# A change to a kernel

A Trainium2 kernel in raw Bass. Each change is traced through the code before it is run; then its result is given, and at the end why.

## The inputs

From the reference program:

~~~python
kernel_name = 'mk_xattn_seq_d2_seqx_r4_e4fad8'
~~~

The reference program's inputs, by name, type and shape:

~~~text
x: float32 [4, 512, 320]
ctx_2048: float32 [4, 512, 512]
fside_S_0: float32 [512]
L0_xattn_Wq: float32 [320, 320]
L0_xattn_Wk: float32 [320, 512]
L0_xattn_Wv: float32 [320, 512]
L0_xattn_Wk_ip: float32 [320, 512]
L0_xattn_Wv_ip: float32 [320, 512]
L0_xattn_Wo: float32 [320, 320]
L0_xattn_bo: float32 [320]
L1_xattn_W_q: float32 [320, 320]
L1_xattn_W_k: float32 [512, 320]
L1_xattn_W_v: float32 [512, 320]
L1_xattn_W_k_ip: float32 [512, 320]
L1_xattn_W_v_ip: float32 [512, 320]
L1_xattn_W_out: float32 [320, 320]
L1_xattn_b_out: float32 [320]
~~~

## The kernel

This version passes the check below. Parts that the changes do not touch are left out, as marked.

~~~python
from contextlib import ExitStack
import concourse.bass as bass
from concourse import mybir
ACT = mybir.ActivationFunctionType
ALU = mybir.AluOpType
AX = mybir.AxisListType
F32 = mybir.dt.float32
F32R = mybir.dt.float32r
P = 128
BATCH, S, C, E, T = 4, 512, 320, 512, 512
HEADS, D = 20, 16
TEXT0 = 77
IPN = 4
TEXT1 = T - IPN
SCALE = float(D) ** -0.5
SEM_SCALE = 0.5
EPS = 1e-12
SC = S // P
TB = T // P
EB = E // P
CB = [P, P, C - 2 * P]
CBN = len(CB)
PART = D
SCORE_ROWS = 3 * PART
FULL_ROWS = 2 * SCORE_ROWS
SHIFT_ROW = FULL_ROWS
SHIFT_ROWS = 2
ALL_ROWS = SHIFT_ROW + SHIFT_ROWS
SLOTS = 4
TURNS = HEADS // SLOTS
SLOT_LOADS = 16
SHIFTS = SHIFT_ROWS * 16
ROW_PARTS = {"q": (0, 0, 1), "k": (0, 1, 0)}
ROW_TARGETS = {"q": ((0, 1), (2,)), "k": ((0, 2), (1,))}
STORES = CBN * 2 * 16
FIRST_LOADS = 2 * 3 * 16
HEAD_LOADS = (TURNS - 1) * SLOT_LOADS
V0W = 2 * (D + 1)
V0S = 2 * V0W
GA = T - P
GV = GA + D
GW = GV + D
GN = TEXT1 - P
OUT1 = 24
A1, V1, NA, NB = 0, IPN, IPN + D, IPN + D + 1
HO = IPN + 2 * D
SZW = IPN + 1
NEXT = (
    [(name, m, "D") for m in range(CBN) for name in ("k0", "q0")]
    + [("v0t", 0, "A")]
    + [("v0i", t, "A") for t in range(TB)]
)
JOBS = (
    [("k1", m, "D") for m in range(CBN)]
    + [("tr0", m, "A") for m in range(CBN)]
    + [("x1", m, "D") for m in range(CBN)]
    + [("q1", m, "D") for m in range(CBN)]
# ... lines 58 to 64 left out
LATE = [("g", i) for i in range(TB)] + [("v1", t) for t in range(TB)] + [("ipn", 0), ("vip", 0)]
BETWEEN = [("v0t", 0)] + [("v0i", t) for t in range(TB)] + [("tr1", m) for m in range(CBN)] + [("y", m) for m in range(CBN)]
JOB = {(name, m): k for k, (name, m, _) in enumerate(JOBS)}
FIRST_NEXT = JOB["k0", 0]
FREED_BY = [e for _, _, e in JOBS]
BEFORE = {e: [x for _, _, x in NEXT].count(e) for e in "AD"}
PER_B = {e: FREED_BY.count(e) for e in "AD"}
HIGHS = [(name, m) for name in ("k1", "q1") for m in range(CBN)] + [(name, m) for m in range(CBN) for name in ("k0", "q0")]
FIRST = "first"
RING = 4
RING_NEXT = {("k0", 0): 2, ("q0", 0): 3, ("k0", 1): 0, ("q0", 1): 1, ("k0", 2): 2, ("q0", 2): 3}
RING_BEFORE = {("k0", 2): ("k0", 0), ("q0", 2): ("q0", 0)}
WEIGHTS = 16 * (4 + 6 + 2 * CBN + 1)
CREDIT = 8
CREDIT1 = 2 * CREDIT
def build(nc, xT, ctxT, mask, wq0, wk0, wv0, wki0, wvi0, wo0, bo0, wq1, wk1, wv1, wki1, wvi1, wo1, bo1, outT):
    with ExitStack() as ctx:
        def sb(name, shape, dt=F32):
            return ctx.enter_context(nc.sbuf_tensor(name, shape, dt))
        def sem(name):
            return ctx.enter_context(nc.semaphore(name))
        scratch_of = [nc.dram_tensor(f"parts{l}", [3, TURNS, D, SLOTS, 2, S], F32, kind="Internal").ap() for l in range(2)]
        scratch = {f"{n}{l}": scratch_of[l][:, :, :, :, i, :] for l in range(2) for i, n in enumerate("qk")}
        vip_dram = nc.dram_tensor("vip_rows", [IPN, C], F32, kind="Internal").ap()
        w_small = {n: sb(f"w_{n}", [P, CBN, C]) for n in ("q0", "o0", "q1", "o1")}
        w_big = {n: sb(f"w_{n}", [P, EB, C]) for n in ("k0", "v0", "ki0", "vi0", "k1", "v1", "ki1", "vi1")}
        bias_o = [sb(f"bias_o{l}", [P, CBN]) for l in range(2)]
        mask_sb = sb("mask_sb", [P, SC])
        ctx_sb = sb("ctx_sb", [P, EB, T])
# ... lines 94 to 99 left out
        v0_sb = sb("v0_sb", [P, 1 + TB, HEADS, D])
# ... lines 101 to 103 left out
        gram_low = sb("gram_low", [P, TB, GA], F32R)
        ip_sq = sb("ip_sq", [P, EB, IPN])
        v0_slot = [sb(f"v0_slot{p}", [P, TB, V0S], F32R) for p in range(2)]
        vip = sb("vip", [IPN, C])
        vip_rep = sb("vip_rep", [P, IPN, C])
        slots = sb("slots", [ALL_ROWS, SLOTS, 2, S], F32R)
        q_slots, k_slots = slots[:, :, 0, :], slots[:, :, 1, :]
# ... lines 111 to 113 left out
        probsT_high = [sb(f"probsT_high{p}", [P, TB, S], F32R) for p in range(2)]
        probsT_low = [sb(f"probsT_low{p}", [P, TB, S], F32R) for p in range(2)]
        probs = [sb(f"probs{p}", [P, SC, S]) for p in range(2)]
        half_high = sb("half_high", [P, SC, P], F32R)
        exp_bias = [sb(f"exp_bias{p}", [P, SC]) for p in range(2)]
        sz = [sb(f"sz{p}", [P, SC, SZW]) for p in range(2)]
        head_out = [sb(f"head_out{p}", [P, SC, HO + 2]) for p in range(2)]
# ... lines 121 to 133 left out
        ip_norm2 = sb("ip_norm2", [P, IPN])
        rip = sb("rip", [P, IPN])
        fused = sb("fused", [P, nd, IPN])
        wide = [probs[i][:, :, :].rearrange("p c s -> p (c s)")[:, 0:nd * D].rearrange("p (n d) -> p n d", d=D)
                for i in range(2)]
        halves = {"k": [t[:, 0:CBN, :] for t in probsT_high], "q": [t[:, 0:CBN, :] for t in probsT_low]}
        parts = {n: halves[n[0]] for n in scratch}
        parts["q1"] = [x_sb[:, :, :].bitcast(F32R),
                       out_all[:, 0:CBN * S].rearrange("p (k s) -> p k s", k=CBN).bitcast(F32R)]
        ps_s = ctx.enter_context(nc.psum_tensor("ps_s", [P, 2, 512], F32))
        ps_t = ctx.enter_context(nc.psum_tensor("ps_t", [P, 2, 512], F32))
        ps_w = [ctx.enter_context(nc.psum_tensor(f"ps_w{i}", [P, 512], F32)) for i in range(2)]
        ps_b = ctx.enter_context(nc.psum_tensor("ps_b", [P, 512], F32))
        ps_m = ctx.enter_context(nc.psum_tensor("ps_m", [P, 512], F32))
        ring = [ps_s[:, 0, :], ps_s[:, 1, :], ps_t[:, 0, :], ps_t[:, 1, :]]
        late_ring = [ps_w[0][:, :], ps_w[1][:, :], ps_b[:, :]]
        late = {job: late_ring[i % len(late_ring)] for i, job in enumerate(LATE)}
        late.update({job: late_ring[i % len(late_ring)] for i, job in enumerate(BETWEEN)})
        weights0_in = {n: sem(f"weights0_in_{n}") for n in "kqv"}
        weights_in = sem("weights_in")
        filled, built = sem("filled"), sem("built")
        ident_r_in = sem("ident_r_in")
# ... lines 156 to 158 left out
        job_done = sem("job_done")
        freed = {"A": sem("freed_by_act"), "D": sem("freed_by_dve")}
        high_in = sem("high_in")
        ip_sq_in = sem("ip_sq_in")
        stored = {n: sem(f"stored_{n}") for n in scratch}
        vip_stored, vip_rep_in = sem("vip_stored"), sem("vip_rep_in")
# ... lines 165 to 178 left out
        half_high_in, less_half = sem("half_high_in"), sem("less_half")
# ... lines 180 to 197 left out
        def left_out(b, k):
            return b == BATCH - 1 if isinstance(b, int) and k > FIRST_NEXT else False
        def jobs_done(b, k):
            if b is FIRST:
                return k - FIRST_NEXT
            return len(JOBS) * b + k + (0 if left_out(b, k) else len(NEXT))
        def freed_value(b, e, k):
            if b is FIRST:
                return CREDIT + FREED_BY[FIRST_NEXT:k].count(e)
            return PER_B[e] * b + CREDIT + FREED_BY[:k].count(e) + (0 if left_out(b, k) else BEFORE[e])
        def wait_freed(eng, b, name, m):
            k = JOB[name, m]
            e = FREED_BY[k]
            eng.wait_ge(freed[e], freed_value(b, e, k + 1))
        def wait_job(eng, b, name, m):
            eng.wait_ge(job_done, jobs_done(b, JOB[name, m] + 1))
        def bank(name, m):
            if (name, m) in late:
                return late[name, m]
            return ring[RING_NEXT[name, m] if (name, m) in RING_NEXT else JOB[name, m] % RING]
        def run_batches(eng, batch):
            for b in range(BATCH):
                batch(b, b < BATCH - 1)
        def fill0(step, batch, b=FIRST):
            step(batch, -2, SLOTS - 2, -1, False, False, True, True, b)
            step(batch, -1, SLOTS - 1, -1, False, True, True, True, b)
        def rows_loaded(eng, b, k, turn):
            eng.wait_ge(rows_in[k % SLOTS], SHIFTS * (TURNS * b + turn + k // SLOTS + 1))
        def run_heads0(step, eng, b):
            for turn in range(TURNS - 1):
                for k in range(SLOTS):
                    step(b, SLOTS * turn + k, k, turn, True, True, True, True)
            for k in range(SLOTS):
                step(b, HEADS - SLOTS + k, k, TURNS - 1, True, k < SLOTS - 1, k < SLOTS - 2, k < SLOTS - 3)
        def run_heads(step, eng, b, after_first=None):
            step(b, -2, SLOTS - 2, -1, False, False, True)
            step(b, -1, SLOTS - 1, -1, False, True, True)
            if after_first:
                after_first()
            for turn in range(TURNS - 1):
                for k in range(SLOTS):
                    step(b, SLOTS * turn + k, k, turn, True, True, True)
            for k in range(SLOTS):
                step(b, HEADS - SLOTS + k, k, TURNS - 1, True, k < SLOTS - 1, k < SLOTS - 2)
        def load_ctx(eng, batch):
            eng.dma_start(ctx_sb[:, :, :], ctxT[batch, :, :].rearrange("(k p) t -> p k t", p=P)).then_inc(ctx_in, 16)
        def load_x(eng, batch):
            eng.dma_start(x_sb[:, 0:2, :], xT[batch, 0:2 * P, :].rearrange("(k p) s -> p k s", p=P)).then_inc(x_in, 16)
            eng.dma_start(x_sb[0:CB[2], 2, :], xT[batch, 2 * P:C, :]).then_inc(x_in, 16)
        block = ctx.enter_context(nc.Block())
        @block.sync
        def _(sp):
            def load_big(n, src, there):
                sp.dma_start(w_big[n][:, :, :], src.rearrange("(k p) n -> p k n", p=P)).then_inc(there, 16)
            def load_small(n, src, there):
                sp.dma_start(w_small[n][:, 0:2, :], src[0:2 * P, :].rearrange("(k p) n -> p k n", p=P)).then_inc(there, 16)
                sp.dma_start(w_small[n][0:CB[2], 2, :], src[2 * P:C, :]).then_inc(there, 16)
            load_ctx(sp, 0)
            load_big("k0", wk0, weights0_in["k"])
            load_big("ki0", wki0, weights0_in["k"])
            load_x(sp, 0)
            load_small("q0", wq0, weights0_in["q"])
            load_big("v0", wv0, weights0_in["v"])
            load_big("vi0", wvi0, weights0_in["v"])
            sp.wait_ge(ip_shift_in, 1)
            sp.dma_start(k_slots[ALL_ROWS - 1:ALL_ROWS, :, :].bitcast(F32),
                         ip_shift[:, :].unsqueeze(1).to_broadcast([1, SLOTS, T])).then_inc(k_rows_in, 16)
# ... lines 265 to 271 left out
            def load_biases():
                for l, src in ((0, bo0), (1, bo1)):
                    for m in range(CBN):
                        sp.dma_start(bias_o[l][0:CB[m], m:m + 1], src[m * P:m * P + CB[m], :]).then_inc(weights_in, 16)
                sp.dma_start(mask_sb[:, :], mask).then_inc(weights_in, 16)
            def store(name, m):
                rows = scratch[name].rearrange("i g d k s -> (g d k) i s")[P * m:P * m + CB[m], :, :]
                for part, at in enumerate(ROW_TARGETS[name[0]]):
                    src = parts[name][part].bitcast(F32)[0:CB[m], m, :]
                    dst = rows[:, at[0]:at[-1] + 1:max(at[-1] - at[0], 1), :]
                    sp.dma_start(dst, src.unsqueeze(1).to_broadcast([CB[m], len(at), S])).then_inc(stored[name], 16)
            def first_heads(l, name):
                of_all = q_slots if name[0] == "q" else k_slots
                for i, part in enumerate(ROW_PARTS[name[0]]):
                    sp.dma_start(of_all[i:SCORE_ROWS:3, :, :].bitcast(F32),
                                 parts[name][part].bitcast(F32)[0:D * SLOTS, 0, :]).then_inc(first_in[l], 16)
# ... lines 288 to 292 left out
            def split_and_loaded(b, batch, l, names):
# ... lines 294 to 296 left out
                    if m == 0:
                        first_heads(l, name)
                    store(name, m)
                if l == 0:
                    shift(batch, 0, 0)
                    shift(batch, 1, 1)
                for name in names:
                    sp.wait_ge(stored[name], STORES * (batch + 1))
                sp.sem_inc(passed, 1)
                for turn in range(TURNS - 1):
                    for k in range(SLOTS):
# ... lines 308 to 315 left out
            def shift(b, n, k):
                sp.wait_ge(max_half, 2 * (HEADS * b + n + 1) + CREDIT)
                for r in range(SHIFT_ROWS):
                    sp.dma_start(q_slots[SHIFT_ROW + r:SHIFT_ROW + r + 1, k, :].bitcast(F32),
                                 row_max[0][k % 2][:, r, :].bitcast(F32)).then_inc(rows_in[k], 16)
# ... lines 321 to 325 left out
            def repeat_ip_values(batch):
                sp.wait_ge(vip_stored, 16 * batch + 16)
                for i in range(IPN):
                    sp.dma_start(vip_rep[:, i, :], vip_dram[i:i + 1, :].to_broadcast([P, C])).then_inc(vip_rep_in, 16)
# ... lines 330 to 339 left out
        def _(pool):
# ... lines 341 to 349 left out
            def step0(b, n, k, turn, use, transposed, scores, scores_next, last=FIRST):
                par = k % 2
                if scores:
                    pool.wait_ge(oT_moved, HEADS * b + n + 1 + CREDIT) if use else None
                    pool.sem_inc(passed, 1)
                    pieces = [(slice(0, 1), slice(0, D), v0_sb[:, 0:1, n + 2, :]),
                              (slice(0, TB), slice(D + 1, 2 * D + 1), v0_sb[:, 1:1 + TB, n + 2, :])]
                    for blocks, cols, src in pieces:
                        last = nc.gpsimd.tensor_copy(v0_slot[par][:, blocks, cols], src)
                    last.then_inc(v0_high, 1)
                    pool.wait_ge(v0_high, HEADS * b + n + 3)
                    pool.sem_inc(passed, 1)
                    for blocks, cols, src in pieces:
                        low = slice(cols.start + V0W, cols.stop + V0W)
                        last = nc.gpsimd.tensor_tensor(v0_slot[par][:, blocks, low], src, v0_slot[par][:, blocks, cols].bitcast(F32),
                                                       ALU.subtract)
                    last.then_inc(v0_in, 1)
                if transposed:
                    pool.wait_ge(pt_block[0], TB * (HEADS * b + n + 1) + TB + CREDIT1)
                    nc.gpsimd.tensor_tensor(probsT_low[1 - par][:, TB - 1, :], probsT[:, TB - 1, :],
                                            probsT_high[1 - par][:, TB - 1, :].bitcast(F32), ALU.subtract).then_inc(low_last, 1)
            def values_of(b, head, par):
                src = v1_sb[:, :, :].rearrange("p t (h d) -> p t h d", d=D)[:, :, head, :]
                nc.gpsimd.tensor_copy(gram[par][:, :, GA:GV], src).then_inc(v_high, 1)
                pool.wait_ge(v_high, HEADS * b + head + 1)
                pool.sem_inc(passed, 1)
                nc.gpsimd.tensor_tensor(gram[par][:, :, GV:GW], src, gram[par][:, :, GA:GV].bitcast(F32), ALU.subtract)\
                    .then_inc(v_in, 1)
# ... lines 378 to 412 left out
            def batch(b, ahead):
                run_heads0(step0, pool, b)
                def gram_ready():
                    pool.wait_ge(stored["q1"], STORES * (b + 1))
                    wait_freed(pool, b, "v1", TB - 1)
                    pool.sem_inc(passed, 1)
                    values_of(b, 0, 0)
                    wait_freed(pool, b, "g", TB - 1)
                    pool.sem_inc(passed, 1)
                    for i in range(TB):
                        lo = P * max(i, 1) - P
                        nc.gpsimd.tensor_copy(gram[1][:, i, lo:GA], gram[0][:, i, lo:GA])
                    values_of(b, 1, 1)
                run_heads(step1, pool, b, gram_ready)
                if ahead:
                    wait_freed(pool, b, "v0i", TB - 1)
                    pool.sem_inc(passed, 1)
                    fill0(step0, b + 1, b)
            run_batches(pool, batch)
        @block.scalar
        def _(act):
            act.wait_ge(built, 1)
            nc.scalar.activation(ident_r[:, :], ident[:, :], ACT.Copy).then_inc(ident_r_in, 1)
            for i, s in enumerate((freed["A"], oT_moved, p_chunk, pt_block[0], pt_block[1])):
                nc.scalar.activation(dump[:, i:i + 1], ident[:, 0:1], ACT.Copy).then_inc(s, CREDIT1 if s in pt_block else CREDIT)
            act.wait_ge(dve_consts_in, 1)
            def high(b, name, m):
                wait_job(act, b, name, m)
                nc.scalar.activation(parts[name][0][0:CB[m], m, :], bank(name, m)[0:CB[m], :],
                                     ACT.Copy).then_inc(high_in, 1)
            def shift(b, n, k):
                act.wait_ge(maxT_done, HEADS * b + n + 2)
                nc.scalar.activation(q_slot[(k + 1) % SLOTS][SHIFT_ROW:ALL_ROWS, :], ps_m[0:SHIFT_ROWS, :], ACT.Copy)\
                    .then_inc(shift_in, 1)
            def expT(b, l, n, par, t):
                g = HEADS * b + n
                act.wait_ge(st_block[l], TB * (g + 1) + t + 1)
                nc.scalar.activation(probsT_high[1 - par][:, t, :], ps_t[:, t % 2, :], ACT.Exp, scale=SCALE)
                if l == 1:
                    act.wait_ge(low_block[1], TB * g + t + 1 + CREDIT)
                elif t < TB - 1:
                    act.wait_ge(low_block[0], (TB - 1) * g + t + 1 + CREDIT)
                else:
                    act.wait_ge(low_last, g + 1 + CREDIT)
                nc.scalar.activation(probsT[:, t, :], ps_t[:, t % 2, :], ACT.Exp, scale=SCALE).then_inc(pt_block[l], 1)
            def step0(b, n, k, turn, use, transposed, scores, scores_next, last=FIRST):
                par = k % 2
                if transposed and not use:
                    act.wait_ge(stored["k0"], STORES * (b + 1))
                if transposed:
                    expT(b, 0, n, par, 0)
                    expT(b, 0, n, par, 1)
                if use:
                    act.wait_ge(oT_done, HEADS * b + n + 1)
                    nc.scalar.activation(outT0[par], ps_w[par][0:V0S, :], ACT.Copy).then_inc(oT_moved, 1)
                if transposed:
                    expT(b, 0, n, par, 2)
                if transposed:
                    expT(b, 0, n, par, 3)
            def step1(b, n, k, turn, use, transposed, scores):
                par = k % 2
                g = HEADS * b + n
                def exps(c):
                    act.wait_ge(z_done, SC * g + c + 1 + CREDIT) if use else None
                    act.wait_ge(bias_in, SC * (g + 2) + c + 1)
                    nc.scalar.activation(probs[par][:, c, 0:TEXT1], ps_s[:, c % 2, 0:TEXT1], ACT.Exp,
                                         bias=exp_bias[par][:, c:c + 1], scale=SCALE,
                                         accum_out=sz[par][:, c, IPN:IPN + 1]).then_inc(p_chunk, 1)
# ... lines 481 to 487 left out
                    shift(b, n, k)
                if second:
                    gram_rows(b, 2)
                    act.wait_ge(stored["k1"], STORES * (b + 1))
                for c in range(SC):
                    if scores and c == 0:
                        exps(0)
# ... lines 495 to 512 left out
            def v0_text(b):
                wait_job(act, b, "v0t", 0)
                nc.scalar.activation(v0_sb[0:TEXT0, 0, :, :],
                                     bank("v0t", 0)[0:TEXT0, 0:C].rearrange("p (h d) -> p h d", d=D),
                                     ACT.Copy).then_inc(freed["A"], 1)
            def v0_ip(b, t):
                wait_job(act, b, "v0i", t)
                nc.scalar.activation(v0_sb[:, 1 + t, :, :],
                                     bank("v0i", t)[:, 0:C].rearrange("p (h d) -> p h d", d=D),
                                     ACT.Copy, scale=ip_rows[:, :] if t == 0 else 1.0).then_inc(freed["A"], 1)
            def gram_rows(b, i):
                wait_job(act, b, "g", i)
                src = bank("g", i)
                diag = P if i < TB - 1 else P - IPN
                dst = gram00[:, 0, :] if i == 0 else gram[0][:, i, P * (i - 1):P * (i - 1) + diag]
                nc.scalar.activation(dst, src[:, 0:diag], ACT.Copy, scale=2.0 if i == 0 else 1.0)
                nc.scalar.activation(gram[0][:, i, P * i - P + diag:GA], src[:, diag:T - P * i], ACT.Copy, scale=2.0)\
                    .then_inc(gram_high, 1)
            def v1_rows(b, t):
                wait_job(act, b, "v1", t)
                nc.scalar.activation(v1_sb[:, t, :], bank("v1", t)[:, 0:C], ACT.Copy).then_inc(freed["A"], 1)
            def move_transposed(b, name):
                for m in range(CBN):
                    wait_job(act, b, name, m)
                    nc.scalar.activation(heads_outT[0:CB[m], m, :], bank(name, m)[0:CB[m], :], ACT.Copy).then_inc(freed["A"], 1)
            def highs(b, name):
                for m in range(CBN):
                    high(b, name, m)
            def batch(b, ahead):
                run_heads0(step0, act, b)
                highs(b, "k1")
                move_transposed(b, "tr0")
                highs(b, "q1")
                def context_done():
                    wait_freed(act, b, "vip", 0)
                    act.dma_start(vip_dram, vip[:, :]).then_inc(vip_stored, 16)
                    if ahead:
                        act.wait_ge(stored["q1"], STORES * (b + 1))
                        load_ctx(act, b + 1)
                        load_x(act, b + 1)
                run_heads(step1, act, b, context_done)
                if ahead:
                    high(b, "k0", 0)
                act.wait_ge(ask_root, b + 1)
                nc.scalar.activation(root[:, :], root[:, :], ACT.Sqrt).then_inc(root_in, 1)
                if ahead:
                    high(b, "q0", 0)
                act.wait_ge(ask_exp, b + 1)
                nc.scalar.activation(fused[:, :, :], fused[:, :, :], ACT.Exp).then_inc(exp_in, 1)
                if ahead:
                    for name, m in HIGHS[2 * CBN + 2:]:
                        high(b, name, m)
                    v0_text(b)
                    for t in range(TB):
                        v0_ip(b, t)
                move_transposed(b, "tr1")
                if ahead:
                    fill0(step0, b + 1, b)
            for name, m in HIGHS[2 * CBN:]:
                high(FIRST, name, m)
            v0_text(FIRST)
            for t in range(TB):
# ... lines 575 to 579 left out
        def _(dve):
# ... lines 581 to 606 left out
            CHAIN_B = 26
            def link(b, ins):
                links[0] += 1
                ins.then_inc(chain, 1)
                dve.wait_ge(chain, CHAIN_B * b + links[0] + CHAIN0)
            def low(b, name, m):
                wait_job(dve, b, name, m)
                k = HIGHS.index((name, m))
                dve.wait_ge(high_in, k - 2 * CBN + 1 if b is FIRST else 4 * CBN * b + 2 * CBN + k + 1)
                nc.vector.tensor_tensor(parts[name][1][0:CB[m], m, :], bank(name, m)[0:CB[m], :],
                                        parts[name][0][0:CB[m], m, :].bitcast(F32), ALU.subtract).then_inc(freed["D"], 1)
            def lowT(b, l, n, par, t):
                dve.wait_ge(pt_block[l], TB * (HEADS * b + n + 1) + t + 1 + CREDIT1)
                nc.vector.tensor_tensor(probsT_low[1 - par][:, t, :], probsT[:, t, :], probsT_high[1 - par][:, t, :].bitcast(F32),
                                        ALU.subtract).then_inc(low_block[l], 1)
            def output(b, m):
                wait_job(dve, b, "y", m)
                nc.vector.scalar_tensor_tensor(out=x1_sb[0:CB[m], m, :], in0=bank("y", m)[0:CB[m], :],
                                               scalar=bias_o[1][0:CB[m], m:m + 1], in1=x1_sb[0:CB[m], m, :],
                                               op0=ALU.add, op1=ALU.add).then_inc(freed["D"], 1)
# ... lines 627 to 632 left out
            def step0(b, n, k, turn, use, transposed, scores, scores_next, last=FIRST):
                par = k % 2
                outputs = transposed and not use and last is not FIRST
                first = not use and not transposed
                if first and last is FIRST:
                    maxima0(b, 0, 0, 0)
                if scores:
                    maxima0(b, n + 2, 1, par)
                if first:
                    maxima0(b, 1, 0, 1)
                if outputs:
                    output(last, 0)
                if transposed and not use:
                    dve.wait_ge(stored["q0"], STORES * (b + 1))
                if transposed:
                    lowT(b, 0, n, par, 0)
                if scores_next and not first:
                    rows_loaded(dve, b, k + 1, turn)
                    maxima0(b, n + 3, 0, 1 - par)
                if outputs:
                    output(last, 1)
                if transposed:
                    lowT(b, 0, n, par, 1)
                if outputs:
                    output(last, 2)
                if use:
                    dve.wait_ge(o_done, HEADS * b + n + 1)
                    nc.vector.tensor_reduce(out=o0_all[:, n, :, :],
                                            in_=ps_b[:, 0:SC * V0S].rearrange("p (c a w) -> p c w a", c=SC, a=2),
                                            axis=AX.X, op=ALU.add).then_inc(o_moved, 1)
                if transposed:
                    lowT(b, 0, n, par, 2)
# ... lines 665 to 736 left out
            def ip_context(b):
                wait_job(dve, b, "ipn", 0)
                nc.vector.tensor_copy(ip_norm2[:, :], bank("ipn", 0)[:, 0:IPN]).then_inc(freed["D"], 1)
                wait_job(dve, b, "vip", 0)
                nc.vector.tensor_copy(vip[:, :], bank("vip", 0)[0:IPN, 0:C]).then_inc(freed["D"], 1)
            def lows(b, name):
                for m in range(CBN):
                    low(b, name, m)
            def batch(b, ahead):
                links[0] = 0
# ... lines 747 to 783 left out
                nc.vector.reciprocal(rip[:, :], root[:, nd:nd + IPN])
                link(b, nc.vector.reciprocal(stat[:, :, 4], root[:, 0:nd]))
                link(b, nc.vector.tensor_tensor(rn, rn, rz, ALU.mult))
                link(b, nc.vector.tensor_tensor(fused[:, :, :], o1[:, :, A1:A1 + IPN], rn.to_broadcast([P, nd, IPN]), ALU.mult))
                for i in range(IPN):
                    last = nc.vector.tensor_scalar(fused[:, :, i], fused[:, :, i], rip[:, i:i + 1], SEM_SCALE / 2, ALU.mult, ALU.mult)
                link(b, last)
# ... lines 791 to 828 left out
                else:
                    for m in range(CBN):
                        output(b, m)
            for name, m in HIGHS[2 * CBN:]:
                low(FIRST, name, m)
            fill0(step0, 0)
            run_batches(dve, batch)
        @block.tensor
        def _(pe):
            def mm(out, lhsT, rhs, start, stop):
                return nc.tensor.matmul(out, lhsT, rhs, start=start, stop=stop)
            def free_bank(b, name, m):
                k = JOB[name, m]
                if (name, m) in late:
                    jobs = LATE if (name, m) in LATE else BETWEEN
                    i = jobs.index((name, m))
                    if i >= len(late_ring):
                        wait_freed(pe, b, *jobs[i - len(late_ring)])
                elif (name, m) in RING_NEXT:
                    if (name, m) in RING_BEFORE:
                        wait_freed(pe, b, *RING_BEFORE[name, m])
                elif k < RING:
                    for e in "AD":
                        pe.wait_ge(freed[e], freed_value(b, e, 0))
                else:
                    wait_freed(pe, b, *JOBS[k - RING][0:2])
                return bank(name, m)
            def over_e(out, lhs, rhs):
                for e in range(EB):
                    last = mm(out, lhs(e), rhs(e), e == 0, e == EB - 1)
                return last
            def over_c(out, w, m, src):
                for e in range(CBN):
                    last = mm(out, w[0:CB[e], e, m * P:m * P + CB[m]], src[0:CB[e], e, :], e == 0, e == CBN - 1)
                return last
# ... lines 864 to 867 left out
            def scoresT_block(slot, t, out):
                return mm(out, k_slot[slot][:, P * t:P * t + P], q_slot[slot][:, :], True, True)
# ... lines 870 to 874 left out
            def wait_slot(b, l, k, turn, ahead):
                pe.wait_ge(slots_in[l][(k + ahead) % SLOTS], HEAD_LOADS * b + SLOT_LOADS * (turn + (k + ahead) // SLOTS) + CREDIT)
# ... lines 877 to 891 left out
                def values_high(t):
                    pe.wait_ge(pt_block[0], TB * g + t + 1 + CREDIT1)
                    mm(ps_w[par][0:V0S, :], v0_slot[par][:, t, :], probsT_high[par][:, t, :], t == 0, False)
# ... lines 895 to 1037 left out
            def ip_context(b):
                pe.wait_ge(ip_sq_in, b + 1)
                over_e(free_bank(b, "ipn", 0)[:, 0:IPN], lambda e: ones[:, :].to_broadcast([P, P]), lambda e: ip_sq[:, e, :]).then_inc(job_done, 1)
                over_e(free_bank(b, "vip", 0)[0:IPN, 0:C], lambda e: ctx_sb[:, e, TEXT1:T], lambda e: w_big["vi1"][:, e, :])\
                    .then_inc(job_done, 1)
            def keys(b, name, split, text, ms=range(CBN)):
                for m in ms:
                    out, cols = free_bank(b, name, m), slice(m * P, m * P + CB[m])
                    over_e(out[0:CB[m], 0:text], lambda e: w_big[name][:, e, cols], lambda e: ctx_sb[:, e, 0:text])
                    over_e(out[0:CB[m], text:T], lambda e: w_big[split][:, e, cols], lambda e: ctx_sb[:, e, text:T])\
                        .then_inc(job_done, 1)
            def by_channels(b, name, w, src, ms=range(CBN)):
                for m in ms:
                    over_c(free_bank(b, name, m)[0:CB[m], :], w_small[w], m, src).then_inc(job_done, 1)
            def by_keys(b, name, w, t):
                over_e(free_bank(b, name, t)[:, 0:C], lambda e: ctx_sb[:, e, P * t:P * t + P],
                       lambda e: w_big[w][:, e, :]).then_inc(job_done, 1)
            def gram_of_context(b, i):
                over_e(free_bank(b, "g", i)[:, 0:T - P * i], lambda e: ctx_sb[:, e, P * i:P * i + P],
                       lambda e: ctx_sb[:, e, P * i:T]).then_inc(job_done, 1)
            def queries_keys0(b, batch):
                pe.wait_ge(ctx_in, 16 * batch + 16)
                if b is FIRST:
                    pe.wait_ge(weights0_in["k"], 32)
                for m in range(CBN):
                    keys(b, "k0", "ki0", TEXT0, (m,))
                    if m == 0:
                        pe.wait_ge(x_in, 32 * batch + 32)
                        if b is FIRST:
                            pe.wait_ge(weights0_in["q"], 32)
                    by_channels(b, "q0", "q0", x_sb, (m,))
            def values0(b):
# ... lines 1070 to 1075 left out
            def transposed_heads(b, name, l):
                pe.wait_ge(heads_ready, 2 * b + l + 1)
                for m in range(CBN):
                    out = free_bank(b, name, m)
                    pe.sem_inc(passed, 1)
                    for c in range(SC):
                        last = nc.tensor.transpose(out[0:CB[m], P * c:P * c + P], heads_out[:, c, P * m:P * m + CB[m]],
                                                   ident[:, :])
                    last.then_inc(job_done, 1)
            def batch(b, ahead):
                run_heads0(step0, pe, b)
                pe.wait_ge(weights_in, WEIGHTS)
                keys(b, "k1", "ki1", TEXT1)
                transposed_heads(b, "tr0", 0)
                wait_freed(pe, b, "tr0", CBN - 1)
                by_channels(b, "x1", "o0", heads_outT)
                wait_freed(pe, b, "x1", CBN - 1)
                by_channels(b, "q1", "q1", x1_sb)
                def before_use():
                    wait_freed(pe, b, "vip", 0)
                    pe.sem_inc(passed, 1)
                run_heads(step1, pe, b, before_use)
                if ahead:
                    queries_keys0(b, b + 1)
                pe.wait_ge(z_done, SC * HEADS * (b + 1) + CREDIT)
                pe.wait_ge(zb_done, 2 * HEADS * (b + 1) + CREDIT)
                if ahead:
                    fill0(step0, b + 1, b)
                    wait_freed(pe, b, "y", CBN - 1)
                else:
                    transposed_heads(b, "tr1", 1)
                    wait_freed(pe, b, "tr1", CBN - 1)
                    by_channels(b, "y", "o1", heads_outT)
# ... lines 1109 to 1115 left out
def kernel(x, ctx_2048, fside_S_0, L0_xattn_Wq, L0_xattn_Wk, L0_xattn_Wv, L0_xattn_Wk_ip, L0_xattn_Wv_ip, L0_xattn_Wo,
# ... lines 1117 to 1121 left out
    given = {
        "xT": np.asarray(x).transpose(0, 2, 1),
        "ctxT": np.asarray(ctx_2048).transpose(0, 2, 1),
        "mask": np.asarray(fside_S_0).reshape(SC, P).T,
        "wq0": np.asarray(L0_xattn_Wq).T,
        "wk0": np.asarray(L0_xattn_Wk).T,
        "wv0": np.asarray(L0_xattn_Wv).T,
        "wki0": np.asarray(L0_xattn_Wk_ip).T,
# ... lines 1130 to 1141 left out
    for name in ("wq0", "wk0", "wki0", "wq1", "wk1", "wki1"):
        w = given[name]
        given[name] = w.reshape(-1, TURNS, SLOTS, D).transpose(0, 1, 3, 2).reshape(-1, C)
    arrays, args = {}, []
    for name, a in given.items():
        a = np.ascontiguousarray(a)
        arrays[f"in_{name}"] = a
        args.append(nc.dram_tensor(f"in_{name}", a.shape, mybir.dt.from_np(a.dtype), kind="ExternalInput").ap())
    out = nc.dram_tensor("outT", [BATCH, C, S], F32, kind="ExternalOutput").ap()
# ... lines 1151 to 1154 left out
~~~

## The check

Each version is built for the chip and then run in the instruction-level simulator with its race detector on. The run must end, and the outputs must be finite and agree with the reference within bounds. A version can fail by a data race, a semaphore race, a deadlock, NaN or inf, wrong values, a read of memory that it has not written, or a refusal by the build. The simulator fills memory that was never written with NaN and refuses most reads of bytes that still belong to an earlier tile. The race detector takes semaphore waits and drains, with what follows from them, as order. Queue order serves between TensorE's matmuls and transposes, except in the row-tile case below; on another engine it does not order a compute instruction's write after an earlier compute instruction's read, whatever the distance. It also counts as data races, when nothing orders them, two engines on one PSUM bank and 32-partition quadrant, reads included; two matmuls from different row tiles of one tiling mode into one bank and quadrant; and two Pool instructions in which different Q7 cores both read or both write the same 16 partitions, the cores being counted from each operand's start partition. A wait on an engine's compute instruction covers its earlier compute instructions. Most reads of SBUF or PSUM bytes last written under another tensor's name are refused, padding included.

## Change 1, to the kernel above

~~~diff
--- before.py
+++ after.py
@@ -20,6 +20,10 @@
 EB = E // P
 CB = [P, P, C - 2 * P]
 CBN = len(CB)
+C2 = 2 * P
+KEYS1 = 2
+BLOCKS = {"k0": CBN, "q0": CBN, "k1": KEYS1, "q1": CBN}
+ROWS = {(name, m): P if (name, m) == ("k0", CBN - 1) else CB[m] for name in BLOCKS for m in range(BLOCKS[name])}
 PART = D
 SCORE_ROWS = 3 * PART
 FULL_ROWS = 2 * SCORE_ROWS
@@ -32,7 +36,7 @@
 SHIFTS = SHIFT_ROWS * 16
 ROW_PARTS = {"q": (0, 0, 1), "k": (0, 1, 0)}
 ROW_TARGETS = {"q": ((0, 1), (2,)), "k": ((0, 2), (1,))}
-STORES = CBN * 2 * 16
+STORES = {"k0": (CBN + 1) * 2 * 16, "q0": CBN * 2 * 16, "k1": KEYS1 * 2 * 16, "q1": CBN * 2 * 16}
 FIRST_LOADS = 2 * 3 * 16
 HEAD_LOADS = (TURNS - 1) * SLOT_LOADS
 V0W = 2 * (D + 1)
@@ -51,7 +55,7 @@
     + [("v0i", t, "A") for t in range(TB)]
 )
 JOBS = (
-    [("k1", m, "D") for m in range(CBN)]
+    [("k1", m, "D") for m in range(KEYS1)]
     + [("tr0", m, "A") for m in range(CBN)]
     + [("x1", m, "D") for m in range(CBN)]
     + [("q1", m, "D") for m in range(CBN)]
@@ -69,7 +73,8 @@
 FREED_BY = [e for _, _, e in JOBS]
 BEFORE = {e: [x for _, _, x in NEXT].count(e) for e in "AD"}
 PER_B = {e: FREED_BY.count(e) for e in "AD"}
-HIGHS = [(name, m) for name in ("k1", "q1") for m in range(CBN)] + [(name, m) for m in range(CBN) for name in ("k0", "q0")]
+HIGHS1 = [(name, m) for name in ("k1", "q1") for m in range(BLOCKS[name])]
+HIGHS = HIGHS1 + [(name, m) for m in range(CBN) for name in ("k0", "q0")]
 FIRST = "first"
 RING = 4
 RING_NEXT = {("k0", 0): 2, ("q0", 0): 3, ("k0", 1): 0, ("q0", 1): 1, ("k0", 2): 2, ("q0", 2): 3}
@@ -77,7 +82,7 @@
 WEIGHTS = 16 * (4 + 6 + 2 * CBN + 1)
 CREDIT = 8
 CREDIT1 = 2 * CREDIT
-def build(nc, xT, ctxT, mask, wq0, wk0, wv0, wki0, wvi0, wo0, bo0, wq1, wk1, wv1, wki1, wvi1, wo1, bo1, outT):
+def build(nc, xT, ctxT, mask, wkt, wq0, wk0, wv0, wki0, wvi0, wo0, bo0, wq1, wk1, wv1, wki1, wvi1, wo1, bo1, outT):
     with ExitStack() as ctx:
         def sb(name, shape, dt=F32):
             return ctx.enter_context(nc.sbuf_tensor(name, shape, dt))
@@ -87,7 +92,9 @@
         scratch = {f"{n}{l}": scratch_of[l][:, :, :, :, i, :] for l in range(2) for i, n in enumerate("qk")}
         vip_dram = nc.dram_tensor("vip_rows", [IPN, C], F32, kind="Internal").ap()
         w_small = {n: sb(f"w_{n}", [P, CBN, C]) for n in ("q0", "o0", "q1", "o1")}
-        w_big = {n: sb(f"w_{n}", [P, EB, C]) for n in ("k0", "v0", "ki0", "vi0", "k1", "v1", "ki1", "vi1")}
+        width = {"k0": C2 + P, "ki0": C2 + P, "k1": C2, "ki1": C2}
+        w_big = {n: sb(f"w_{n}", [P, EB, width.get(n, C)]) for n in ("k0", "v0", "ki0", "vi0", "k1", "v1", "ki1", "vi1")}
+        w_kt = sb("w_kt", [P, EB, P])
         bias_o = [sb(f"bias_o{l}", [P, CBN]) for l in range(2)]
         mask_sb = sb("mask_sb", [P, SC])
         ctx_sb = sb("ctx_sb", [P, EB, T])
@@ -104,7 +111,6 @@
         gram_low = sb("gram_low", [P, TB, GA], F32R)
         ip_sq = sb("ip_sq", [P, EB, IPN])
         v0_slot = [sb(f"v0_slot{p}", [P, TB, V0S], F32R) for p in range(2)]
-        vip = sb("vip", [IPN, C])
         vip_rep = sb("vip_rep", [P, IPN, C])
         slots = sb("slots", [ALL_ROWS, SLOTS, 2, S], F32R)
         q_slots, k_slots = slots[:, :, 0, :], slots[:, :, 1, :]
@@ -114,7 +120,7 @@
         probsT_high = [sb(f"probsT_high{p}", [P, TB, S], F32R) for p in range(2)]
         probsT_low = [sb(f"probsT_low{p}", [P, TB, S], F32R) for p in range(2)]
         probs = [sb(f"probs{p}", [P, SC, S]) for p in range(2)]
-        half_high = sb("half_high", [P, SC, P], F32R)
+        half_high = v0_sb[:, 1:1 + TB, :, :].rearrange("p t h d -> p (t h d)")[:, 0:SC * P].rearrange("p (c k) -> p c k", c=SC).bitcast(F32R)
         exp_bias = [sb(f"exp_bias{p}", [P, SC]) for p in range(2)]
         sz = [sb(f"sz{p}", [P, SC, SZW]) for p in range(2)]
         head_out = [sb(f"head_out{p}", [P, SC, HO + 2]) for p in range(2)]
@@ -134,6 +140,7 @@
         ip_norm2 = sb("ip_norm2", [P, IPN])
         rip = sb("rip", [P, IPN])
         fused = sb("fused", [P, nd, IPN])
+        vip = fused[0:IPN, :, :].rearrange("r n i -> r (n i)")
         wide = [probs[i][:, :, :].rearrange("p c s -> p (c s)")[:, 0:nd * D].rearrange("p (n d) -> p n d", d=D)
                 for i in range(2)]
         halves = {"k": [t[:, 0:CBN, :] for t in probsT_high], "q": [t[:, 0:CBN, :] for t in probsT_low]}
@@ -149,7 +156,7 @@
         late_ring = [ps_w[0][:, :], ps_w[1][:, :], ps_b[:, :]]
         late = {job: late_ring[i % len(late_ring)] for i, job in enumerate(LATE)}
         late.update({job: late_ring[i % len(late_ring)] for i, job in enumerate(BETWEEN)})
-        weights0_in = {n: sem(f"weights0_in_{n}") for n in "kqv"}
+        weights0_in = {n: sem(f"weights0_in_{n}") for n in ("k", "rest", "q", "v")}
         weights_in = sem("weights_in")
         filled, built = sem("filled"), sem("built")
         ident_r_in = sem("ident_r_in")
@@ -214,7 +221,7 @@
         def bank(name, m):
             if (name, m) in late:
                 return late[name, m]
-            return ring[RING_NEXT[name, m] if (name, m) in RING_NEXT else JOB[name, m] % RING]
+            return ring[RING_NEXT[name, m] if (name, m) in RING_NEXT else (JOB[name, m] + 1) % RING]
         def run_batches(eng, batch):
             for b in range(BATCH):
                 batch(b, b < BATCH - 1)
@@ -253,10 +260,14 @@
                 sp.dma_start(w_small[n][:, 0:2, :], src[0:2 * P, :].rearrange("(k p) n -> p k n", p=P)).then_inc(there, 16)
                 sp.dma_start(w_small[n][0:CB[2], 2, :], src[2 * P:C, :]).then_inc(there, 16)
             load_ctx(sp, 0)
-            load_big("k0", wk0, weights0_in["k"])
-            load_big("ki0", wki0, weights0_in["k"])
+            def load_keys(cols, there):
+                for n, src in (("k0", wk0), ("ki0", wki0)):
+                    sp.dma_start(w_big[n][:, :, cols], src[:, cols].rearrange("(k p) n -> p k n", p=P)).then_inc(there, 16)
+            load_keys(slice(0, P), weights0_in["k"])
             load_x(sp, 0)
             load_small("q0", wq0, weights0_in["q"])
+            load_keys(slice(P, C2 + P), weights0_in["rest"])
+            sp.dma_start(w_kt[:, :, :], wkt.rearrange("(k p) n -> p k n", p=P)).then_inc(weights0_in["rest"], 16)
             load_big("v0", wv0, weights0_in["v"])
             load_big("vi0", wvi0, weights0_in["v"])
             sp.wait_ge(ip_shift_in, 1)
@@ -274,10 +285,11 @@
                     for m in range(CBN):
                         sp.dma_start(bias_o[l][0:CB[m], m:m + 1], src[m * P:m * P + CB[m], :]).then_inc(weights_in, 16)
                 sp.dma_start(mask_sb[:, :], mask).then_inc(weights_in, 16)
-            def store(name, m):
-                rows = scratch[name].rearrange("i g d k s -> (g d k) i s")[P * m:P * m + CB[m], :, :]
+            def store(name, m, to=None, first=0):
+                to = to or name
+                rows = scratch[to].rearrange("i g d k s -> (g d k) i s")[P * m:P * m + CB[m], :, :]
                 for part, at in enumerate(ROW_TARGETS[name[0]]):
-                    src = parts[name][part].bitcast(F32)[0:CB[m], m, :]
+                    src = parts[name][part].bitcast(F32)[first:first + CB[m], m, :]
                     dst = rows[:, at[0]:at[-1] + 1:max(at[-1] - at[0], 1), :]
                     sp.dma_start(dst, src.unsqueeze(1).to_broadcast([CB[m], len(at), S])).then_inc(stored[name], 16)
             def first_heads(l, name):
@@ -297,11 +309,13 @@
                     if m == 0:
                         first_heads(l, name)
                     store(name, m)
+                    if ROWS[name, m] > CB[m]:
+                        store(name, m, "k1", CB[m])
                 if l == 0:
                     shift(batch, 0, 0)
                     shift(batch, 1, 1)
                 for name in names:
-                    sp.wait_ge(stored[name], STORES * (batch + 1))
+                    sp.wait_ge(stored[name], STORES[name] * (batch + 1))
                 sp.sem_inc(passed, 1)
                 for turn in range(TURNS - 1):
                     for k in range(SLOTS):
@@ -413,7 +427,7 @@
             def batch(b, ahead):
                 run_heads0(step0, pool, b)
                 def gram_ready():
-                    pool.wait_ge(stored["q1"], STORES * (b + 1))
+                    pool.wait_ge(stored["q1"], STORES["q1"] * (b + 1))
                     wait_freed(pool, b, "v1", TB - 1)
                     pool.sem_inc(passed, 1)
                     values_of(b, 0, 0)
@@ -438,8 +452,8 @@
             act.wait_ge(dve_consts_in, 1)
             def high(b, name, m):
                 wait_job(act, b, name, m)
-                nc.scalar.activation(parts[name][0][0:CB[m], m, :], bank(name, m)[0:CB[m], :],
-                                     ACT.Copy).then_inc(high_in, 1)
+                rows = ROWS[name, m]
+                nc.scalar.activation(parts[name][0][0:rows, m, :], bank(name, m)[0:rows, :], ACT.Copy).then_inc(high_in, 1)
             def shift(b, n, k):
                 act.wait_ge(maxT_done, HEADS * b + n + 2)
                 nc.scalar.activation(q_slot[(k + 1) % SLOTS][SHIFT_ROW:ALL_ROWS, :], ps_m[0:SHIFT_ROWS, :], ACT.Copy)\
@@ -458,7 +472,7 @@
             def step0(b, n, k, turn, use, transposed, scores, scores_next, last=FIRST):
                 par = k % 2
                 if transposed and not use:
-                    act.wait_ge(stored["k0"], STORES * (b + 1))
+                    act.wait_ge(stored["k0"], STORES["k0"] * (b + 1))
                 if transposed:
                     expT(b, 0, n, par, 0)
                     expT(b, 0, n, par, 1)
@@ -488,7 +502,7 @@
                     shift(b, n, k)
                 if second:
                     gram_rows(b, 2)
-                    act.wait_ge(stored["k1"], STORES * (b + 1))
+                    act.wait_ge(stored["k1"], STORES["k1"] * (b + 1))
                 for c in range(SC):
                     if scores and c == 0:
                         exps(0)
@@ -517,6 +531,8 @@
                                      ACT.Copy).then_inc(freed["A"], 1)
             def v0_ip(b, t):
                 wait_job(act, b, "v0i", t)
+                if t == 0 and b is not FIRST:
+                    act.wait_ge(less_half, HEADS * (b + 1))
                 nc.scalar.activation(v0_sb[:, 1 + t, :, :],
                                      bank("v0i", t)[:, 0:C].rearrange("p (h d) -> p h d", d=D),
                                      ACT.Copy, scale=ip_rows[:, :] if t == 0 else 1.0).then_inc(freed["A"], 1)
@@ -536,7 +552,7 @@
                     wait_job(act, b, name, m)
                     nc.scalar.activation(heads_outT[0:CB[m], m, :], bank(name, m)[0:CB[m], :], ACT.Copy).then_inc(freed["A"], 1)
             def highs(b, name):
-                for m in range(CBN):
+                for m in range(BLOCKS[name]):
                     high(b, name, m)
             def batch(b, ahead):
                 run_heads0(step0, act, b)
@@ -547,7 +563,7 @@
                     wait_freed(act, b, "vip", 0)
                     act.dma_start(vip_dram, vip[:, :]).then_inc(vip_stored, 16)
                     if ahead:
-                        act.wait_ge(stored["q1"], STORES * (b + 1))
+                        act.wait_ge(stored["q1"], STORES["q1"] * (b + 1))
                         load_ctx(act, b + 1)
                         load_x(act, b + 1)
                 run_heads(step1, act, b, context_done)
@@ -560,7 +576,7 @@
                 act.wait_ge(ask_exp, b + 1)
                 nc.scalar.activation(fused[:, :, :], fused[:, :, :], ACT.Exp).then_inc(exp_in, 1)
                 if ahead:
-                    for name, m in HIGHS[2 * CBN + 2:]:
+                    for name, m in HIGHS[len(HIGHS1) + 2:]:
                         high(b, name, m)
                     v0_text(b)
                     for t in range(TB):
@@ -568,7 +584,7 @@
                 move_transposed(b, "tr1")
                 if ahead:
                     fill0(step0, b + 1, b)
-            for name, m in HIGHS[2 * CBN:]:
+            for name, m in HIGHS[len(HIGHS1):]:
                 high(FIRST, name, m)
             v0_text(FIRST)
             for t in range(TB):
@@ -612,9 +628,10 @@
             def low(b, name, m):
                 wait_job(dve, b, name, m)
                 k = HIGHS.index((name, m))
-                dve.wait_ge(high_in, k - 2 * CBN + 1 if b is FIRST else 4 * CBN * b + 2 * CBN + k + 1)
-                nc.vector.tensor_tensor(parts[name][1][0:CB[m], m, :], bank(name, m)[0:CB[m], :],
-                                        parts[name][0][0:CB[m], m, :].bitcast(F32), ALU.subtract).then_inc(freed["D"], 1)
+                dve.wait_ge(high_in, k - len(HIGHS1) + 1 if b is FIRST else len(HIGHS) * b + 2 * CBN + k + 1)
+                rows = ROWS[name, m]
+                nc.vector.tensor_tensor(parts[name][1][0:rows, m, :], bank(name, m)[0:rows, :],
+                                        parts[name][0][0:rows, m, :].bitcast(F32), ALU.subtract).then_inc(freed["D"], 1)
             def lowT(b, l, n, par, t):
                 dve.wait_ge(pt_block[l], TB * (HEADS * b + n + 1) + t + 1 + CREDIT1)
                 nc.vector.tensor_tensor(probsT_low[1 - par][:, t, :], probsT[:, t, :], probsT_high[1 - par][:, t, :].bitcast(F32),
@@ -643,7 +660,7 @@
                 if outputs:
                     output(last, 0)
                 if transposed and not use:
-                    dve.wait_ge(stored["q0"], STORES * (b + 1))
+                    dve.wait_ge(stored["q0"], STORES["q0"] * (b + 1))
                 if transposed:
                     lowT(b, 0, n, par, 0)
                 if scores_next and not first:
@@ -740,7 +757,7 @@
                 wait_job(dve, b, "vip", 0)
                 nc.vector.tensor_copy(vip[:, :], bank("vip", 0)[0:IPN, 0:C]).then_inc(freed["D"], 1)
             def lows(b, name):
-                for m in range(CBN):
+                for m in range(BLOCKS[name]):
                     low(b, name, m)
             def batch(b, ahead):
                 links[0] = 0
@@ -784,6 +801,7 @@
                 nc.vector.reciprocal(rip[:, :], root[:, nd:nd + IPN])
                 link(b, nc.vector.reciprocal(stat[:, :, 4], root[:, 0:nd]))
                 link(b, nc.vector.tensor_tensor(rn, rn, rz, ALU.mult))
+                dve.wait_ge(vip_stored, 16 * (b + 1))
                 link(b, nc.vector.tensor_tensor(fused[:, :, :], o1[:, :, A1:A1 + IPN], rn.to_broadcast([P, nd, IPN]), ALU.mult))
                 for i in range(IPN):
                     last = nc.vector.tensor_scalar(fused[:, :, i], fused[:, :, i], rip[:, i:i + 1], SEM_SCALE / 2, ALU.mult, ALU.mult)
@@ -829,7 +847,7 @@
                 else:
                     for m in range(CBN):
                         output(b, m)
-            for name, m in HIGHS[2 * CBN:]:
+            for name, m in HIGHS[len(HIGHS1):]:
                 low(FIRST, name, m)
             fill0(step0, 0)
             run_batches(dve, batch)
@@ -1040,12 +1058,16 @@
                 over_e(free_bank(b, "ipn", 0)[:, 0:IPN], lambda e: ones[:, :].to_broadcast([P, P]), lambda e: ip_sq[:, e, :]).then_inc(job_done, 1)
                 over_e(free_bank(b, "vip", 0)[0:IPN, 0:C], lambda e: ctx_sb[:, e, TEXT1:T], lambda e: w_big["vi1"][:, e, :])\
                     .then_inc(job_done, 1)
-            def keys(b, name, split, text, ms=range(CBN)):
+            def keys(b, name, split, text, ms):
                 for m in ms:
-                    out, cols = free_bank(b, name, m), slice(m * P, m * P + CB[m])
-                    over_e(out[0:CB[m], 0:text], lambda e: w_big[name][:, e, cols], lambda e: ctx_sb[:, e, 0:text])
-                    over_e(out[0:CB[m], text:T], lambda e: w_big[split][:, e, cols], lambda e: ctx_sb[:, e, text:T])\
-                        .then_inc(job_done, 1)
+                    out, cols = free_bank(b, name, m), slice(m * P, m * P + P)
+                    over_e(out[:, 0:text], lambda e: w_big[name][:, e, cols], lambda e: ctx_sb[:, e, 0:text])
+                    over_e(out[:, text:T], lambda e: w_big[split][:, e, cols], lambda e: ctx_sb[:, e, text:T]).then_inc(job_done, 1)
+            def last_keys(b):
+                out, cols = free_bank(b, "k0", CBN - 1), slice(C2, C2 + P)
+                over_e(out[:, 0:TEXT0], lambda e: w_big["k0"][:, e, cols], lambda e: ctx_sb[:, e, 0:TEXT0])
+                over_e(out[:, TEXT0:TEXT1], lambda e: w_big["ki0"][:, e, cols], lambda e: ctx_sb[:, e, TEXT0:TEXT1])
+                over_e(out[:, TEXT1:T], lambda e: w_kt[:, e, :], lambda e: ctx_sb[:, e, TEXT1:T]).then_inc(job_done, 1)
             def by_channels(b, name, w, src, ms=range(CBN)):
                 for m in ms:
                     over_c(free_bank(b, name, m)[0:CB[m], :], w_small[w], m, src).then_inc(job_done, 1)
@@ -1060,7 +1082,12 @@
                 if b is FIRST:
                     pe.wait_ge(weights0_in["k"], 32)
                 for m in range(CBN):
-                    keys(b, "k0", "ki0", TEXT0, (m,))
+                    if m == 1 and b is FIRST:
+                        pe.wait_ge(weights0_in["rest"], 48)
+                    if m < CBN - 1:
+                        keys(b, "k0", "ki0", TEXT0, (m,))
+                    else:
+                        last_keys(b)
                     if m == 0:
                         pe.wait_ge(x_in, 32 * batch + 32)
                         if b is FIRST:
@@ -1085,7 +1112,7 @@
             def batch(b, ahead):
                 run_heads0(step0, pe, b)
                 pe.wait_ge(weights_in, WEIGHTS)
-                keys(b, "k1", "ki1", TEXT1)
+                keys(b, "k1", "ki1", TEXT1, range(KEYS1))
                 transposed_heads(b, "tr0", 0)
                 wait_freed(pe, b, "tr0", CBN - 1)
                 by_channels(b, "x1", "o0", heads_outT)
@@ -1123,6 +1150,7 @@
         "xT": np.asarray(x).transpose(0, 2, 1),
         "ctxT": np.asarray(ctx_2048).transpose(0, 2, 1),
         "mask": np.asarray(fside_S_0).reshape(SC, P).T,
+        "wkt": np.asarray(L1_xattn_W_k_ip)[:, 0:P],
         "wq0": np.asarray(L0_xattn_Wq).T,
         "wk0": np.asarray(L0_xattn_Wk).T,
         "wv0": np.asarray(L0_xattn_Wv).T,
@@ -1142,6 +1170,12 @@
     for name in ("wq0", "wk0", "wki0", "wq1", "wk1", "wki1"):
         w = given[name]
         given[name] = w.reshape(-1, TURNS, SLOTS, D).transpose(0, 1, 3, 2).reshape(-1, C)
+    whole = {name: given[name] for name in ("wk0", "wki0", "wk1", "wki1")}
+    both = 2 * P
+    given["wk0"] = np.concatenate([whole["wk0"], whole["wk1"][:, both:]], axis=1)
+    given["wki0"] = np.concatenate([whole["wki0"], whole["wk1"][:, both:]], axis=1)
+    given["wkt"] = np.concatenate([whole["wki0"][:, both:], whole["wki1"][:, both:]], axis=1)
+    given["wk1"], given["wki1"] = whole["wk1"][:, 0:both], whole["wki1"][:, 0:both]
     arrays, args = {}, []
     for name, a in given.items():
         a = np.ascontiguousarray(a)
~~~

### Trace

1. The diff in order.
- Constants: ROWS, BLOCKS and KEYS1=2; STORES becomes a dict; JOBS drops ("k1",2); HIGHS1 is added.
- `build` gains `wkt`. `w_big` widths become 384 for k0/ki0 and 256 for k1/ki1. `w_kt` is new.
- `vip` becomes a view of `fused`. `half_high` becomes a view of `v0_sb` blocks 1 on.
- A "rest" semaphore is added, and `bank` uses (JOB+1)%RING.
- SP: split key loads, and `store` with `to` and `first`.
- ACT and DVE: row counts, STORES[name], HIGHS offsets, a `less_half` wait in `v0_ip`, and a `vip_stored` wait on DVE.
- PE: `keys`, `last_keys`, and the waits around them.
- Host: concatenated weights.

2. Weight algebra. Block k0,2 covers columns 256:384. Host `wk0` is 320+64=384 wide, with tail [k0 last 64 | k1 last 64]. `wki0` has tail [ki0 | k1]. `wkt` is [ki0 | ki1], 128 wide.
- `last_keys` gives tokens 0:77 -> k0|k1, 77:508 -> ki0|k1, 508:512 -> ki0|ki1.
- Layer 0 splits at 77 and layer 1 at 508, so all three ranges match for both halves.
- The head permutation runs before the concatenation, so rows 64:128 are k1 scratch rows 256:320. The values hold.

3. Arguments. `args` follows the order of `given`: xT, ctxT, mask, wkt, wq0. Reassigning `given["wkt"]` keeps its place. Does the name `L1_xattn_W_k_ip` exist? The rest of the signature of `kernel` is left out, so this is not judged.

4. Loads. "k" gets two DMAs, 32, over columns 0:128, and PE reads only those for m=0. "rest" gets 2+1 DMAs, 48; PE waits 48 at m=1 on FIRST, before columns 128:384 and `w_kt`. No byte of these tensors is read before its wait.

5. Ring banks. JOB numbers: k1 0,1; tr0 2..4; x1 5..7; q1 8..10. With +1, the banks are k1 -> 1,2; tr0 -> 3,0,1; x1 -> 2,3,0; q1 -> 1,2,3.
- The old banks of tr0, x1 and q1 were the same.
- tr0,2 (k=4) waits on JOBS[0]=k1,0, bank 1. x1,0 waits on k1,1, bank 2. x1,2 (k=7) waits on JOBS[3]=tr0,1, bank 0. q1,0 waits on tr0,2, bank 1. Each is the bank's preceding user.

6. Does tr0,1 now lack a wait for bank 0? It has k=3<RING, so it waits only for the previous batch's frees. No k1 block is in bank 0 now; the last user is layer 0 scores. `transposed_heads` waits `heads_ready`, which stands for layer 0 outputs. Bank 2 (`ps_t` 0) is now entered by k1,1, the second job, instead of k1,2, the third. ACT's second Exp on a block increments `pt_block`, and `values_high` on PE waits on it for each t before the layer ends. Bank 2 is drained.

7. `high_in`. FIRST issues six, and each batch but the last 5+6=11.
- FIRST low for k0,0: k=5, waits 5-5+1=1.
- Batch 0, k1,0: 0+6+0+1=7. q1,2: k=4, waits 11.
- Next k0,0 in batch 0: k=5, waits 12; the sequence has 6+5+1=12.
- Batch 3, q1,2: 33+6+5=44, and 6+33+5=44 are issued.
The ACT slice `HIGHS[len(HIGHS1)+2:]` starts at k0,1, after k0,0 and q0,0.

8. Full-height k0,2. `last_keys` writes all 128 rows of bank 2; `high` and `low` read and write `ROWS`=128. The low half waits on `high_in`, so ACT and DVE do not meet on the bank. The three token ranges are separate closed groups with start at e==0. A later start clears bits and leaves the earlier range's data, as the Trainium skill's PSUM page says, so finished columns stay.

9. Store counts. k0: three ordinary stores plus one to k1, each two DMAs of 16, makes 128; STORES["k0"]=(3+1)*32=128. k1: 2*32=64. q: 96. The loop header of `split_and_loaded` is left out; its printed body indexes `ROWS[name, m]`, which has no ("k1",2).

10. Can layer 1 load k1 rows 256:320 before they land? They count in `stored["k0"]`. SP waits 128*(batch+1) on it in layer 0, before layer 0's turns and so before layer 1's. They are present.

11. Can the store for batch b+1 overwrite those rows while batch b still loads them? The store follows `low` of k0,2, hence its PE job. PE issues `queries_keys0` after `run_heads(step1)`, whose heads use `wait_slot` on `slots_in[l]`. Head 19 needs turn 4's load complete, which closes the DRAM WAR. `probsT_high` and its partner are not reused until ACT's wait for 128 on `stored["k0"]`, or PE's layer 1 work further on.

12. `half_high` on `v0_sb`. 4*320=1280 elements from block 1; the view takes 512, so blocks 1 and 2. Block 0 with its filled rows beyond 77 is outside. Both uses carry the name `v0_sb`.
- Could the layer 1 write hit Pool's last `v0_sb` read? Pool reads head 19 at n=17 and increments `v0_in`; the layer 0 output of that head goes through PE, DVE and `heads_ready` before layer 1 scores. Ordered by data flow, though the exact PE wait is in lines left out.

13. Can `v0_ip` overwrite a live `half_high`? At t=0 ACT waits for the v0i job, queued on PE after `run_heads`. It then waits `less_half` for 20*(b+1): 20, 40, 60 for b=0,1,2. The bodies of `less_half_high` and `half_rounded` are left out; one increment per head would be exact, and the name says the subtraction is its source. Later t follow the same wait, so block 2 is covered.

14. `vip` on `fused`. The view must be [4,320]; `wide` and `accum` shapes treat nd as SC*HEADS=80, and 80*4=320. DVE writes vip, and ACT waits its free before the DMA. Before the printed tail write to `fused`, DVE waits `vip_stored` for 16*(b+1); the DMA was issued early in layer 1, so no cycle arises. Next batch's vip write comes in b+1 layer 1, after PE and ACT results that depend on later DVE instructions, so old `fused` reads are behind it. All `fused` rows are rewritten before Exp.

15. Space. +2048 for `w_kt`, +2048 for k0/ki0, -2048 for k1/ki1, -2048 for `half_high`, -1280 for `vip`: it shrinks. In `keys` and `last_keys` the PE operands are at most 128 columns of weights and 508 of output, legal within a bank.

16. Weighing. No printed line yields a fault. The riskiest new access is `v0_ip` over `half_high`, closed by `act.wait_ge(less_half, HEADS * (b + 1))` together with the v0i job wait; the residue is the unseen increment. The forecast is a pass.

Verdict before the run: it passes the check (chance of passing: 82 in 100).

### Result

The version passed the check. It also gave the right result on a Trainium2 chip.

## Why change 1 passed

A near version was refused by the build:

~~~text
AssertionError: ran out of SBUF while allocating tensor fused (dt.float32[128, 80, 4]); need 1280B, have 560B (base=228784, top=229344)
  line 1183, in kernel: build(nc, *args, out)
  line 142, in build: fused = sb("fused", [P, nd, IPN])
  line 88, in sb: return ctx.enter_context(nc.sbuf_tensor(name, shape, dt))
~~~

From that version to this one:

~~~diff
--- before.py
+++ after.py
@@ -121,5 +121,5 @@
         probsT_low = [sb(f"probsT_low{p}", [P, TB, S], F32R) for p in range(2)]
         probs = [sb(f"probs{p}", [P, SC, S]) for p in range(2)]
-        half_high = sb("half_high", [P, SC, P], F32R)
+        half_high = v0_sb[:, 1:1 + TB, :, :].rearrange("p t h d -> p (t h d)")[:, 0:SC * P].rearrange("p (c k) -> p c k", c=SC).bitcast(F32R)
         exp_bias = [sb(f"exp_bias{p}", [P, SC]) for p in range(2)]
         sz = [sb(f"sz{p}", [P, SC, SZW]) for p in range(2)]
@@ -222,5 +222,5 @@
             if (name, m) in late:
                 return late[name, m]
-            return ring[RING_NEXT[name, m] if (name, m) in RING_NEXT else JOB[name, m] % RING]
+            return ring[RING_NEXT[name, m] if (name, m) in RING_NEXT else (JOB[name, m] + 1) % RING]
         def run_batches(eng, batch):
             for b in range(BATCH):
@@ -532,4 +532,6 @@
             def v0_ip(b, t):
                 wait_job(act, b, "v0i", t)
+                if t == 0 and b is not FIRST:
+                    act.wait_ge(less_half, HEADS * (b + 1))
                 nc.scalar.activation(v0_sb[:, 1 + t, :, :],
                                      bank("v0i", t)[:, 0:C].rearrange("p (h d) -> p h d", d=D),
~~~

The build's own limit decides this case, and the message states it. In the near version `fused` "need 1280B, have 560B", so it is 720 B short. Of the three places that differ, only one takes space: there `half_high = sb("half_high", [P, SC, P], F32R)`, 4 × 128 × 4 = 2048 B per partition. As a view of `v0_sb` it costs nothing: the room before `fused` becomes 2608 B, with about 1,300 B left after it.

The message puts the top at 229344 B, just under the 224 KiB (229376 B) that the Trainium skill's SBUF page gives as active; the page's about 208 KiB usable is that less the 16 KiB DMA scratch. The message governs this build.

The view takes 512 elements: all 320 of block 1 and 192 of block 2. The easiest break is therefore `v0_ip` writing the next batch's values there while `half_high` is still being read. ACT first takes `wait_job(act, b, "v0i", t)`, then `act.wait_ge(less_half, HEADS * (b + 1))`, for 20, 40 and 60. The instruction that increments `less_half` is left out, so which reader the wait covers is likely rather than shown. A version with the view but without that wait is not run; the message shows only the space fault.

The trace in hindsight. Steps 13 and 15 decided it. Step 15's net change recounts: 2048 + 2048 − 2048 − 2048 − 1280 = −1280 B. Without the `half_high` view it is +768 B, and the near version's 720 B shortfall means the earlier kernel had at most 48 B spare.

Step 14 had weak support: it cites "`accum` shapes", a name not in the printed code, and `wide` only uses `nd`. Its value of 80 is confirmed by the message's `[128, 80, 4]`.

The pass settles step 3's doubt about the name `L1_xattn_W_k_ip` and the loop header in step 9. Steps 12 and 13 rested partly on left-out lines, the end of layer 0 and the increments of `less_half`. The pass supports those orders without printing them.

To carry over. When a nearly full SBUF is relieved by turning a tensor into a view of another, add up the bytes with and without the view. Then check that the host tensor's next writer waits for the view's last readers on every engine.
